# A change to a kernel

A Trainium2 kernel in Tile. Each change is traced through the code before it is run; then its result is given, and at the end why.

## The inputs

From the reference program:

~~~python
kernel_name = 'mk_seq_postln_d1_jaxref_r4_ce2c85'
~~~

The reference program's inputs, by name, type and shape:

~~~text
L0_attn_x: float32 [1, 4096, 256]
L0_attn_W_in: float32 [1024, 256]
L0_attn_W_conv: float32 [512, 1, 4]
L0_attn_b_conv: float32 [512]
L0_attn_W_dt: float32 [512, 512]
L0_attn_b_dt: float32 [512]
L0_attn_W_B: float32 [16, 512]
L0_attn_W_C: float32 [16, 512]
L0_attn_A_log: float32 [512, 16]
L0_attn_W_out: float32 [256, 512]
L0_ffn_router_weight: float32 [32, 256]
L0_ffn_e_score_bias: float32 [32]
L0_ffn_gate_up_proj: float32 [32, 256, 256]
L0_ffn_down_proj: float32 [32, 256, 128]
L0_ffn_shared_gate_w: float32 [256, 256]
L0_ffn_shared_up_w: float32 [256, 256]
L0_ffn_shared_down_w: float32 [256, 256]
~~~

## The kernel

This version passes the check below. Parts that the changes do not touch are left out, as marked.

~~~python
from contextlib import ExitStack
import concourse.bass as bass
import concourse.tile as tile
from concourse import mybir
from concourse.bass import ts
from concourse.masks import make_identity
from concourse._compat import with_exitstack
F32 = mybir.dt.float32
AF = mybir.ActivationFunctionType
ALU = mybir.AluOpType
AX = mybir.AxisListType
PSUM = bass.MemoryType.PSUM
DRAM = bass.MemoryType.DRAM
P = 128
T = 512
NB = T // P
EPS = 1e-5
NORM_MIN = 1e-12
TOP_K = 6
BIG = 1610612736.0
I32 = mybir.dt.int32
PAD = -1.2345678e33
GONE = -3.0e38
def alive(gen):
    try:
        next(gen)
    except StopIteration:
        return False
    return True
def rounds(k):
    for _ in range(k):
        yield
def beside(gens, gap):
    gens, going, wait = list(gens), [], 0
    while gens or going:
        going = [g for g in going if alive(g)]
        if gens and wait <= 0:
            g = gens.pop(0)
            wait = gap
            if alive(g):
                going.append(g)
        wait -= 1
        if gens or going:
            yield
# ... lines 45 to 57 left out
    router_t: bass.AP,
    score_bias: bass.AP,
    gate_up_t: bass.AP,
    down_t: bass.AP,
    sh_gate_t: bass.AP,
    sh_up_t: bass.AP,
    sh_down_t: bass.AP,
    out: bass.AP,
):
    nc = tc.nc
    L, D = x.shape
    KD = D // P
    DI = w_dt_t.shape[0]
    M = DI // P
    G = M // 2
    NS = a_log.shape[1]
    TAPS = w_conv.shape[1]
    H = TAPS - 1
    SIZES = [T] * (L // T)
    NC = len(SIZES)
    AT = [sum(SIZES[:c]) for c in range(NC + 1)]
    E = router_t.shape[1]
    IS = sh_gate_t.shape[1]
    NSH = IS // P
    ID = D
    WT = D + 1
    RW = WT + E
    LANES = 3
    AHEAD = 2
    BANKS = 3
    MORE = 5
    SLOTS = L * TOP_K // P + E - 1
    SLOTS += SLOTS % 2
    DUMMY = float(SLOTS * P)
    QC = -(-SLOTS // P)
    full = [max(0, (AT[c + 1] * TOP_K // P - (E - 1)) // 2 * 2) for c in range(NC)]
    full[NC - 1] = SLOTS
    def blocks(c):
        return SIZES[c] // P
    const = ctx.enter_context(tc.tile_pool(name="const", bufs=1))
    stat = ctx.enter_context(tc.tile_pool(name="stat", bufs=1))
    q1 = ctx.enter_context(tc.tile_pool(name="q1", bufs=1))
    q2 = ctx.enter_context(tc.tile_pool(name="q2", bufs=2))
    dram = ctx.enter_context(tc.tile_pool(name="dram", bufs=2, space=DRAM))
    dr1 = ctx.enter_context(tc.tile_pool(name="dr1", bufs=1, space=DRAM))
    ps_m = ctx.enter_context(tc.tile_pool(name="ps_m", bufs=BANKS, space=PSUM))
# ... lines 104 to 106 left out
    def room():
        while held[0] >= len(pools):
            yield
    def bank(name):
        held[0] += 1
        turn[0] += 1
        return pools[turn[0] % len(pools)].tile([P, T], F32, tag="mm", name=name)
    def free():
        held[0] -= 1
    live = {}
    def take(tag, n):
        while live.get(tag, 0) >= n:
            yield
        live[tag] = live.get(tag, 0) + 1
    def give(tag):
        live[tag] -= 1
    threads = []
    apart_from = [False]
    def step():
        threads[:] = [g for g in threads if alive(g)]
    def drain(*gens):
        while any(g in threads for g in gens):
            step()
    ident = const.tile([P, P], F32, tag="ident", name="ident")
    make_identity(nc, ident)
    def normalize(rows, name):
        n = len(rows)
        mv = stat.tile([P, 16, 2], F32, tag="mv", name=f"mv_{name}", bufs=2)[:, :n]
        for b, row in enumerate(rows):
            st = stat.tile([P, 6], F32, tag="bn", name=f"bn_{name}_{b}", bufs=2)
            nc.vector.bn_stats(st, row)
            nc.vector.bn_aggr(mv[:, b, :], st)
        rstd = stat.tile([P, 16], F32, tag="rstd", name=f"rstd_{name}", bufs=2)[:, :n]
# ... lines 140 to 144 left out
        shift = stat.tile([P, 16], F32, tag="shift", name=f"shift_{name}", bufs=2)[:, :n]
# ... lines 146 to 153 left out
    def load_expert_constants():
        nc.sync.dma_start(rw, router_t.rearrange("(k p) e -> p k e", p=P))
        nc.sync.dma_start(sbias, score_bias.partition_broadcast(P))
        nc.sync.dma_start(sg_w, sh_gate_t.rearrange("(k p) i -> p k i", p=P))
        nc.sync.dma_start(su_w, sh_up_t.rearrange("(k p) i -> p k i", p=P))
        nc.sync.dma_start(sd_w, sh_down_t.rearrange("(k p) d -> p k d", p=P))
        nc.vector.tensor_scalar_mul(sd_w, sd_w, 0.5)
    rw = const.tile([P, KD, E], F32, tag="rw", name="rw")
    sbias = const.tile([P, E], F32, tag="sbias", name="sbias")
    sg_w = const.tile([P, KD, IS], F32, tag="sg_w", name="sg_w")
    su_w = const.tile([P, KD, IS], F32, tag="su_w", name="su_w")
    sd_w = const.tile([P, NSH, D], F32, tag="sd_w", name="sd_w")
    ones = const.tile([P, P], F32, tag="ones", name="ones")
    nc.vector.memset(ones, 1.0)
    upto = const.tile([P, P], F32, tag="upto", name="upto")
    nc.gpsimd.affine_select(
        upto, ones, pattern=[[1, P]], compare_op=ALU.is_ge, fill=0.0,
        base=0, channel_multiplier=-1,
    )
    rows_i = const.tile([P, L // P + 1], I32, tag="rows_i", name="rows_i")
    nc.gpsimd.iota(rows_i, pattern=[[P, L // P + 1]], base=0, channel_multiplier=1)
    place_i = const.tile([P, QC], I32, tag="place_i", name="place_i")
    nc.gpsimd.iota(place_i, pattern=[[P * P, QC]], base=0, channel_multiplier=P)
    place = const.tile([P, QC], F32, tag="place", name="place")
    nc.vector.tensor_copy(place, place_i)
    expert_i = const.tile([P, E], I32, tag="expert_i", name="expert_i")
    nc.gpsimd.iota(expert_i, pattern=[[1, E]], base=0, channel_multiplier=0)
    expert_no = const.tile([P, E], F32, tag="expert_no", name="expert_no")
    nc.vector.tensor_copy(expert_no, expert_i)
    rows_f = const.tile([P, L // P + 1], F32, tag="rows_f", name="rows_f")
    nc.vector.tensor_copy(rows_f, rows_i)
    blank = const.tile([P, RW], F32, tag="blank", name="blank")
    nc.vector.memset(blank, 0.0)
    nc.vector.tensor_copy(blank[:, ID : ID + 1], rows_f[:, L // P : L // P + 1])
    run = const.tile([P, E], F32, tag="run", name="run")
    given = const.tile([P, E], F32, tag="given", name="given")
    done = const.tile([P, E], F32, tag="done", name="done")
    opened = const.tile([P, E], F32, tag="opened", name="opened")
    total = const.tile([P, 2], F32, tag="total", name="total")
    lst = const.tile([P, 2, QC], F32, tag="lst", name="lst")
    for t in (run, given, done, opened, total, lst):
        nc.vector.memset(t, 0.0)
    between = const.tile([P, 1], F32, tag="between", name="between")
    xs = dr1.tile([(SLOTS + 1) * P, RW], F32, tag="xs", name="xs")
    acc = [dr1.tile([L + P, D], F32, tag=f"acc{i}", name=f"acc_{i}") for i in range(LANES)]
    def bound(c):
        return AT[c + 1] * TOP_K // P + E - 1 if c < NC - 1 else SLOTS + 1
    cleared_for = []
    def blanked(lo, hi, c):
        for j in range(lo, hi, 4):
            k = min(j + 4, hi)
            i = nc.sync.dma_start(
                xs[j * P : k * P, :].rearrange("(j p) f -> p j f", p=P),
                blank.unsqueeze(1).to_broadcast([P, k - j, RW]),
            )
            for v in puts + reads:
                tc.declare_no_dep(i.ins, v, reason="tiles not begun")
            cleared_for.append((c, i.ins))
            yield
    def cleared():
        for i in range(LANES):
            for lo in range(0 if i else L, L + P, T):
                hi = min(lo + T, L + P)
                nc.sync.dma_start(
                    acc[i][lo:hi, :].rearrange("(j p) f -> p j f", p=P),
                    blank[:, :D].unsqueeze(1).to_broadcast([P, (hi - lo) // P, D]),
                )
                yield
# ... lines 222 to 224 left out
    def prepare(c):
        nb, Tc = blocks(c), SIZES[c]
        row = row_of[c]
        x1T = q1.tile([P, KD, T], F32, tag="x1T", name=f"x1T_{c}")
        prob = stat.tile([P, NB, E], F32, tag="prob", name=f"prob_{c}")[:, :nb]
        mask = stat.tile([P, NB, E], F32, tag="mask", name=f"mask_{c}")[:, :nb]
        hms = []
        x1T_of[c], hms_of[c] = x1T, hms
        def turned(k):
            yield from room()
            pt = bank(f"pt_{c}_{k}")
            for b in range(nb):
                nc.tensor.transpose(pt[:, ts(b, P)], row[:, b, ts(k, P)], ident)
            yield
            nc.scalar.copy(x1T[:, k, :Tc], pt[:, :Tc])
            free()
        yield from beside([turned(k) for k in range(KD)], 1)
        nc.scalar.copy(
            row[:, :nb, ID : ID + 1],
            rows_f[:, AT[c] // P : AT[c] // P + nb].unsqueeze(2),
        )
        yield
# ... lines 247 to 249 left out
        for b in range(nb):
            for k in range(KD):
                nc.tensor.matmul(
                    lg[:, b, :], x1T[:, k, ts(b, P)], rw[:, k, :],
                    start=(k == 0), stop=(k == KD - 1),
                )
        yield
        yield
        mx = stat.tile([P, NB], F32, tag="mx", name=f"mx_{c}")[:, :nb]
# ... lines 259 to 264 left out
        sm = stat.tile([P, NB], F32, tag="sm", name=f"sm_{c}")[:, :nb]
        nc.vector.tensor_reduce(sm, prob, AX.X, ALU.add)
        nc.vector.reciprocal(sm, sm)
        nc.vector.tensor_mul(prob, prob, sm.unsqueeze(2).to_broadcast([P, nb, E]))
        score = stat.tile([P, NB, E + 2], F32, tag="score", name=f"score_{c}")[:, :nb]
        left = stat.tile([P, NB, E + 2], F32, tag="left", name=f"left_{c}")[:, :nb]
        top = stat.tile([P, NB, 8], F32, tag="top", name=f"top_{c}")[:, :nb]
# ... lines 272 to 283 left out
        sm = stat.tile([P, NB], F32, tag="psm", name=f"psm_{c}")[:, :nb]
        nc.vector.tensor_reduce(sm, prob, AX.X, ALU.add)
        nc.vector.tensor_scalar(sm, sm, NORM_MIN, 2.0, ALU.max, ALU.mult)
        nc.vector.reciprocal(sm, sm)
# ... lines 288 to 291 left out
        def shared(i):
            yield from room()
            pg = bank(f"spg_{c}_{i}")
            for k in range(KD):
                nc.tensor.matmul(
                    pg[:, :Tc], sg_w[:, k, ts(i, P)], x1T[:, k, :Tc],
                    start=(k == 0), stop=(k == KD - 1),
                )
            yield
            gt = q1.tile([P, T], F32, tag="sg", name=f"sg_{c}_{i}")[:, :Tc]
            nc.scalar.activation(gt, pg[:, :Tc], AF.Tanh, scale=0.5)
            yield
            hm = q2.tile([P, T], F32, tag="shm", name=f"shm_{c}_{i}")[:, :Tc]
            nc.vector.scalar_tensor_tensor(hm, gt, 1.0, pg[:, :Tc], ALU.add, ALU.mult)
            free()
            yield from room()
            pu = bank(f"spu_{c}_{i}")
            for k in range(KD):
                nc.tensor.matmul(
                    pu[:, :Tc], su_w[:, k, ts(i, P)], x1T[:, k, :Tc],
                    start=(k == 0), stop=(k == KD - 1),
                )
            yield
            yield
            nc.vector.tensor_mul(hm, hm, pu[:, :Tc])
            free()
            hms.append(hm)
        for i in range(NSH):
            yield from shared(i)
        for h in range(nb // 2):
# ... lines 322 to 324 left out
            for b in range(2):
                for i in range(NSH):
                    nc.tensor.matmul(
                        po[:, b, :], hms[i][:, ts(2 * h + b, P)], sd_w[:, i, :],
                        start=(i == 0), stop=(i == NSH - 1),
                    )
            yield
            yield
            base = q1.tile([P, T], F32, tag="sg", name=f"base_{c}_{h}")
# ... lines 334 to 336 left out
            yield from rounds(3)
            lo = AT[c] + 2 * h * P
            i = nc.sync.dma_start(
                acc[0][lo : lo + 2 * P, :].rearrange("(b p) d -> p b d", p=P), base
# ... lines 341 to 343 left out
    def ranked(c, mask):
        nb = blocks(c)
        at = stat.tile([P, NB, 8], I32, tag="at", name=f"at_{c}")[:, :nb]
        def sm_tile(what, shape=None):
            return stat.tile(shape or [P, E], F32, tag=what, name=f"{what}_{c}")
        before = sm_tile("before", [P, NB, E])[:, :nb]
# ... lines 350 to 389 left out
        def wide(t):
            return t.unsqueeze(1).to_broadcast([P, nb, E])
# ... lines 392 to 413 left out
        nc.vector.scalar_tensor_tensor(
            base, base, -DUMMY, fstart, ALU.add, ALU.subtract
        )
        nc.vector.scalar_tensor_tensor(first, part, 0.0, delta, ALU.is_gt, ALU.mult)
        hot, one, val = (sm_tile(w, [P, QC, E]) for w in ("hot", "one", "val"))
        for q in range(QC):
# ... lines 420 to 427 left out
            nc.vector.scalar_tensor_tensor(
                val[:, q, :], base, at_q, hot[:, q, :], ALU.add, ALU.mult
            )
        def wide_q(t):
            return t.unsqueeze(1).to_broadcast([P, QC, E])
        nc.vector.tensor_mul(one, one, wide_q(first))
        nc.vector.tensor_add(val, val, one)
        nc.vector.tensor_mul(hot, hot, wide_q(expert_no))
        got = sm_tile("got", [P, 2, QC])
        nc.vector.tensor_reduce(got[:, 0, :], val, AX.X, ALU.add)
        nc.vector.tensor_reduce(got[:, 1, :], hot, AX.X, ALU.add)
        nc.vector.tensor_add(lst, lst, got)
        li = stat.tile([P, 2, QC], I32, tag="li", name=f"li_{c}")
# ... lines 441 to 443 left out
        nc.vector.scalar_tensor_tensor(
            moved, end, -float(P), opened, ALU.add, ALU.subtract
        )
        nc.vector.scalar_tensor_tensor(moved, new, 0.0, moved, ALU.is_gt, ALU.mult)
# ... lines 448 to 453 left out
        order = dram.tile([2, QC * P], I32, tag="order", name=f"order_{c}")
# ... lines 455 to 457 left out
    def copies(c, at):
        row, n = row_of[c], 0
        for b in range(blocks(c)):
            for k in range(TOP_K):
                yield
                n += 1
                if n % 3 == 0 and c < NC - 2:
                    yield
                while apart_from[0] and c < NC - 2:
                    yield
                if apart_from[0]:
                    nc.gpsimd.memset(between, 0.0)
                apart_from[0] = True
                i = nc.gpsimd.indirect_dma_start(
                    out=xs,
                    out_offset=bass.IndirectOffsetOnAxis(ap=at[:, b, k : k + 1], axis=0),
# ... lines 474 to 484 left out
                puts_of.setdefault(c, []).append(i.ins.name)
        copied.add(c)
    order_of, values, pair_of = {}, {}, []
    def behind_puts(ins, c):
# ... lines 489 to 495 left out
        for name in puts_of[c]:
            tc.add_manual_dep(
# ... lines 498 to 501 left out
    def loaded(c, j, weights):
        if (j - (full[c - 1] if c else 0)) % 4 == 0:
            n = min(4, full[c] - j)
            v = [
                nc.values_load_multi_w_load_instructions(
                    order_of[c][w : w + 1, j : j + n],
                    engines=[mybir.EngineType.SP]
                    + ([mybir.EngineType.PE] if w and weights is None else []),
                    min_val=0, max_val=most,
                    skip_runtime_bounds_check_because="the lists hold rows and experts",
# ... lines 512 to 518 left out
        xt = q2.tile([P, 2, D + 1], F32, tag="xt", name=f"xt_{j}", bufs=3)
        wt = q2.tile([P, 2], F32, tag="wt", name=f"wt_{j}", bufs=8)
        gu, dn = [], []
        for i in range(2):
# ... lines 523 to 535 left out
            t = weights.tile([P, KD, 2 * P], F32, tag="gu", name=f"gu_{j + i}", bufs=6)
# ... lines 537 to 540 left out
            t = weights.tile([P, D], F32, tag="dn", name=f"dn_{j + i}", bufs=8)
            nc.sync.dma_start(t, down_t[bass.ds(e, 1), :, :].rearrange("o p d -> p (o d)"))
            dn.append(t)
        return xt, wt, gu, dn
    def turned_rows(j, xt):
        yield from take("xsT", 2)
# ... lines 547 to 549 left out
        for i in range(2):
            for k in range(KD):
                nc.tensor.transpose(pt4[:, i, k, :], xt[:, i, ts(k, P)], ident)
        yield
        xT = q2.tile([P, 2, KD, P], F32, tag="xsT", name=f"xsT_{j}")
        nc.scalar.copy(xT.rearrange("p i k t -> p (i k t)"), pt)
        free()
        no = q2.tile([P, 2], I32, tag="no", name=f"no_{j}", bufs=8)
        nc.scalar.copy(no, xt[:, :, D])
        turned_out.add(j)
        yield
        return xT, no
    def added(j, po, wt, no, behind):
        tag, n = ("ytl", 4) if behind else ("yt", 2)
        yield from take(tag, n)
        yt = (f3 if behind else q2).tile([P, 2, D], F32, tag=tag, name=f"{tag}_{j}", bufs=n)
# ... lines 566 to 569 left out
        for i in range(2):
            yield
            apart_from[0] = False
            a = nc.gpsimd.indirect_dma_start(
                out=acc[(j + i) % LANES],
                out_offset=bass.IndirectOffsetOnAxis(ap=no[:, i : i + 1], axis=0),
                in_=yt[:, i, :],
                in_offset=None,
                compute_op=ALU.add,
            )
            adds.append(a.ins)
        give(tag)
    def pair(j, xt, wt, gu, dn):
# ... lines 583 to 585 left out
        for h in range(2):
            for i in range(2):
                for k in range(KD):
                    nc.tensor.matmul(
                        pg[:, h, i, :], gu[i][:, k, ts(h, P)], xT[:, i, k, :],
                        start=(k == 0), stop=(k == KD - 1),
                    )
# ... lines 593 to 595 left out
        gt = q2.tile([P, 2, P], F32, tag="gt", name=f"gt_{j}")
        nc.scalar.activation(gt, pg[:, 0, :, :], AF.Tanh, scale=0.5)
        yield
        hm = q2.tile([P, 2, P], F32, tag="hm", name=f"hm_{j}")
        nc.vector.scalar_tensor_tensor(gt, gt, 1.0, pg[:, 0, :, :], ALU.add, ALU.mult)
        nc.vector.tensor_mul(hm, gt, pg[:, 1, :, :])
        free()
# ... lines 603 to 611 left out
    def tiles(items):
        st, going, begun = {}, [], [0]
        def begin(upto):
            while begun[0] < upto:
                k = begun[0]
                begun[0] += 1
                one = pair if items[k][2] else pair_of[0]
                going.append(one(items[k][1], *st.pop(k)))
                threads.append(going[-1])
                yield from rounds(4 if items[k][2] else 3)
        for i, (c, j, own) in enumerate(items):
            weights = qw if own else None
            if not own and not stored:
                yield from begin(i)
                while not stored:
                    yield
            if c not in copied:
                yield from begin(i)
                while c not in copied:
                    yield
                if c >= NC - 2:
                    yield from rounds(4)
            if weights is not None:
                yield from take("dn", 4)
            while i > 2 and items[i - 3][1] not in turned_out:
                yield
            st[i] = yield from loaded(c, j, weights)
            yield from begin(i + 1 - AHEAD)
            if i < AHEAD:
                yield from rounds(4)
        yield from begin(len(items))
        while any(g in threads for g in going):
            yield
    def stage(c):
        own = c < NC - 2
        return [(c, j, own) for j in range(full[c - 1] if c else 0, full[c], 2)]
    GU = KD * 2 * P
    fw = ctx.enter_context(tc.tile_pool(name="fw", bufs=1))
    wall = fw.tile([P, E, GU + D], F32, tag="wall", name="wall")
    place_in = wall.rearrange("p e i -> p (e i)")
    used = [0]
    def cut(*shape):
        n = 1
        for v in shape:
            n *= v
        t = place_in[:, used[0] : used[0] + n]
        used[0] += n
        assert used[0] <= E * (GU + D)
        if len(shape) == 2:
            return t.rearrange("p (a b) -> p a b", b=shape[1])
        if len(shape) == 3:
            return t.rearrange("p (a b c) -> p a b c", b=shape[1], c=shape[2])
        return t
    def experts():
        return used[0] // (GU + D)
    taps = cut(M, TAPS, P)
    w_dt = cut(M, DI)
    scratch = cut(M, T)
    xin = cut(M, H + T)
    odd = (NC - 1) % 2
    us, dts, xTs = [None, None], [None, None], [None, None]
    us[1 - odd], dts[1 - odd], xTs[1 - odd] = cut(M, T), cut(M, T), cut(KD, T)
    bc_all = cut(T)
    READY = [experts()]
    w_in = cut(KD, 2 * DI)
    xTs[odd] = cut(KD, T)
    READY.append(experts())
    us[odd], dts[odd] = cut(M, T), cut(M, T)
    READY.append(experts())
    z_all = cut(NB, DI)
    w_out = cut(M, D)
    READY.append(E)
    stored, scanned, gated, z_done, rows_in = [], [], set(), set(), set()
    def walls():
        free_at = (
            lambda: True, lambda: NC - 1 in gated, lambda: scanned,
            lambda: NC - 1 in z_done,
        )
        e = 0
        for ready, until in zip(free_at, READY):
            while not ready():
                yield
            while e < until:
                nc.sync.dma_start(
                    wall[:, e, :GU].rearrange("p (k i) -> p k i", k=KD),
                    gate_up_t[e].rearrange("(k p) i -> p k i", p=P),
                )
                nc.sync.dma_start(wall[:, e, GU:], down_t[e])
                e += 1
                yield
                if not scanned:
                    yield from rounds(2)
        stored.append(True)
    qw = ctx.enter_context(tc.tile_pool(name="qw", bufs=6))
    with ExitStack() as c1:
        wp = c1.enter_context(tc.tile_pool(name="w1", bufs=1))
        p3 = c1.enter_context(tc.tile_pool(name="p3", bufs=3))
        ps_y = c1.enter_context(tc.tile_pool(name="ps_y", bufs=1, space=PSUM))
        ps_a = c1.enter_context(tc.tile_pool(name="ps_a", bufs=3, space=PSUM))
        x_in = {}
        def load_x(c):
            t = scratch.rearrange("p m t -> p (m t)")[:, : blocks(c) * D]
            t = t.rearrange("p (b d) -> p b d", d=D)
            nc.sync.dma_start(
                t, x[AT[c] : AT[c] + SIZES[c], :].rearrange("(b p) d -> p b d", p=P)
            )
            x_in[c] = t
        wcv = wp.tile([P, M, TAPS], F32, tag="wcv", name="wcv")
        nc.scalar.dma_start(wcv, w_conv.rearrange("(m p) k -> p m k", p=P))
        load_x(0)
        w_in_v = w_in_t.rearrange("(k p) o -> p k o", p=P)
        nc.sync.dma_start(w_in[:, :, :DI], w_in_v[:, :, :DI])
        bcv = wp.tile([P, M], F32, tag="bcv", name="bcv")
        bdt = wp.tile([P, M], F32, tag="bdt", name="bdt")
        with nc.allow_non_contiguous_dma(reason="two small vectors"):
            nc.scalar.dma_start(bcv, b_conv.rearrange("(m p) -> p m", p=P))
            nc.scalar.dma_start(bdt, b_dt.rearrange("(m p) -> p m", p=P))
        aneg = wp.tile([P, M, NS], F32, tag="aneg", name="aneg")
        nc.scalar.dma_start(aneg, a_log.rearrange("(m p) n -> p m n", p=P))
        w_bc = wp.tile([P, M, 2 * NS], F32, tag="w_bc", name="w_bc")
        nc.sync.dma_start(w_bc, w_bc_t.rearrange("(k p) o -> p k o", p=P))
        nc.sync.dma_start(w_dt, w_dt_t.rearrange("(k p) o -> p k o", p=P))
        nc.sync.dma_start(w_in[:, :, DI:], w_in_v[:, :, DI:])
        nc.sync.dma_start(w_out, w_out_t.rearrange("(k p) o -> p k o", p=P))
        for m in range(M):
            for k in range(TAPS):
                nc.vector.tensor_scalar_mul(taps[:, m, k, :], ident, wcv[:, m, k : k + 1])
        nc.vector.memset(xin[:, :, :H], 0.0)
        hlast = wp.tile([P, NS, M], F32, tag="hlast", name="hlast")
        nc.vector.memset(hlast, 0.0)
        zero = wp.tile([P, 1], F32, tag="zero", name="zero")
        nc.vector.memset(zero, 0.0)
        xT_of, u_of, z_of, dt_of, bcd_of, y_of = {}, {}, {}, {}, {}, {}
        b_of, c_of, du_of, h_of, hc_of = {}, {}, {}, {}, {}
        def front(c, gap):
            nb, Tc = blocks(c), SIZES[c]
            xT = xTs[c % 2]
            xT_of[c] = xT
            def turned(k):
                yield from room()
                pt = bank(f"pxt_{c}_{k}")
                for b in range(nb):
                    nc.tensor.transpose(pt[:, ts(b, P)], x_in[c][:, b, ts(k, P)], ident)
                yield
                nc.scalar.copy(xT[:, k, :Tc], pt[:, :Tc])
                free()
            yield from beside([turned(k) for k in range(KD)], 1)
            if c:
                last = SIZES[c - 1]
                nc.gpsimd.tensor_copy(xin[:, :, 0:H], xin[:, :, last : last + H])
            yield
            u = us[c % 2][:, :, :Tc]
            u_of[c] = u
            def projected(m):
                yield from room()
                px = bank(f"px_{c}_{m}")[:, :Tc]
                for k in range(KD):
                    nc.tensor.matmul(
                        px, w_in[:, k, ts(m, P)], xT[:, k, :Tc],
                        start=(k == 0), stop=(k == KD - 1),
                    )
                yield
                nc.scalar.copy(xin[:, m, H : H + Tc], px)
                free()
                yield
                yield from room()
                pv = bank(f"pv_{c}_{m}")[:, :Tc]
                for k in range(TAPS):
                    nc.tensor.matmul(
                        pv, taps[:, m, k, :], xin[:, m, k : k + Tc],
                        start=(k == 0), stop=(k == TAPS - 1),
                    )
                yield
                nc.scalar.activation(u[:, m, :], pv, AF.Identity, bias=bcv[:, m : m + 1])
                free()
            yield from beside([projected(m) for m in range(M)], gap)
            if c:
                yield from gate(c - 1)
            yield
            nc.scalar.activation(u, u, AF.Silu)
            if c:
                nc.scalar.activation(z_of[c - 1], z_of[c - 1], AF.Silu)
                gated.add(c - 1)
            yield
            yield from room()
            pb = bank(f"pb_{c}")[:, :Tc]
            for k in range(M):
                nc.tensor.matmul(
                    pb[: 2 * NS, :], w_bc[:, k, :], u[:, k, :],
                    start=(k == 0), stop=(k == M - 1),
                )
            yield
            bc = bc_all[: 2 * NS, :Tc]
            nc.scalar.copy(bc, pb[: 2 * NS, :])
            free()
            dt = dts[c % 2][:, :, :Tc]
            e = scratch[:, :, :Tc]
            dt_of[c] = dt
            def stepped(m):
                yield from room()
                pd = bank(f"pd_{c}_{m}")[:, :Tc]
                for k in range(M):
                    nc.tensor.matmul(
                        pd, w_dt[:, k, ts(m, P)], u[:, k, :],
                        start=(k == 0), stop=(k == M - 1),
                    )
                yield
                nc.scalar.activation(dt[:, m, :], pd, AF.Relu, bias=bdt[:, m : m + 1])
                nc.scalar.activation(e[:, m, :], pd, AF.Abs, bias=bdt[:, m : m + 1])
                nc.scalar.activation(e[:, m, :], e[:, m, :], AF.Exp, scale=-1.0)
                nc.scalar.add(pd, e[:, m, :], 1.0)
                yield
                yield
                nc.vector.scalar_tensor_tensor(
                    pd, pd, -1.0, e[:, m, :], ALU.add, ALU.subtract
                )
                nc.vector.tensor_sub(dt[:, m, :], dt[:, m, :], pd)
                free()
            yield
            bcd = dram.tile([2 * NS, T], F32, tag="bcd", name=f"bcd_{c}")[:, :Tc]
            nc.sync.dma_start(bcd, bc)
            bcd_of[c] = bcd
            yield from beside([stepped(m) for m in range(M)], gap)
            for two in range(0, M, 2):
                yield
                while held[0] > len(pools) - 2:
                    yield
                lns = [bank(f"ln_{c}_{m}")[:, :Tc] for m in (two, two + 1)]
                for m, ln in zip((two, two + 1), lns):
                    nc.scalar.activation(ln, e[:, m, :], AF.Ln, bias=1.0)
                yield
                for m, ln in zip((two, two + 1), lns):
                    yield
                    nc.vector.tensor_add(ln, ln, dt[:, m, :])
                    nc.vector.tensor_mul(u[:, m, :], u[:, m, :], ln)
                    nc.scalar.copy(dt[:, m, :], ln)
                    free()
            if c + 1 < NC:
                yield from rounds(4)
                load_x(c + 1)
        def gate(c):
            while c - 1 not in z_done and c:
                yield
            z = z_all[:, : blocks(c)]
            z_of[c] = z
            def projected(b):
                yield from room()
                pz = bank(f"pz_{c}_{b}")
                for k in range(KD):
                    nc.tensor.matmul(
                        pz, xT_of[c][:, k, ts(b, P)], w_in[:, k, DI:],
                        start=(k == 0), stop=(k == KD - 1),
                    )
                yield
                nc.scalar.copy(z[:, b, :], pz)
                free()
            yield from beside([projected(b) for b in range(blocks(c))], 2)
        def last_gate():
            yield from gate(NC - 1)
            yield
            nc.scalar.activation(z_of[NC - 1], z_of[NC - 1], AF.Silu)
            gated.add(NC - 1)
        def load_rows(c):
            yield from rounds(3)
            while c and c - 1 not in copied:
                yield
            yield from rounds(1)
            row_of[c] = q1.tile([P, NB, RW], F32, tag="row", name=f"row_{c}")
            nc.sync.dma_start(
                row_of[c][:, : blocks(c), :D],
                x[AT[c] : AT[c] + SIZES[c], :].rearrange("(b p) d -> p b d", p=P),
            )
            rows_in.add(c)
        def tail(c):
            nb = blocks(c)
            threads.append(load_rows(c))
            while (c, G - 1) not in multiplied:
                yield
            z = z_of[c]
            def turned(b, gts):
                yield from room()
                pg = bank(f"pgt_{c}_{b}")
                for k in range(M):
                    nc.tensor.transpose(pg[:, ts(k, P)], z[:, b, ts(k, P)], ident)
                yield
                gt = q2.tile([P, T], F32, tag="shm", name=f"gyt_{c}_{b}")
                nc.scalar.copy(gt, pg)
                free()
                gts[b] = gt
            for h in range(nb // 2):
                gts = {}
                while c not in rows_in:
                    yield
                yield from beside([turned(b, gts) for b in (2 * h, 2 * h + 1)], 1)
                yield
                yield from room()
                po = bank(f"px1_{c}_{h}").rearrange("p (b d) -> p b d", d=D)
                for b in range(2):
                    for k in range(M):
                        nc.tensor.matmul(
                            po[:, b, :], gts[2 * h + b][:, ts(k, P)], w_out[:, k, :],
                            start=(k == 0), stop=(k == M - 1),
                        )
                if h == nb // 2 - 1:
                    z_done.add(c)
                yield from rounds(3 if c < NC - 1 else 2)
                part = row_of[c][:, 2 * h : 2 * h + 2, :D]
                nc.vector.tensor_add(part, po, part)
                free()
            yield from normalize([row_of[c][:, b, :D] for b in range(nb)], f"a{c}")
            yield
            yield from prepare(c)
        def short(c):
            return SIZES[c] < T
        units = [
            (c, g, s, i) for c in range(NC) for g in range(G)
            for s in range(NS // 2 if short(c) else NS) for i in range(2)
        ]
        def state(q):
            c, g, s, i = units[q]
            return (2 * s + i, 2 * g, 2) if short(c) else (s, 2 * g + i, 1)
        def load_bc(k, which):
            if k >= len(units) // 2:
                return
            c, g, s, _ = units[2 * k]
            t = p3.tile(
# ... lines 938 to 940 left out
            if short(c):
                rows = bcd_of[c].rearrange("(s i w) t -> s w i t", i=2, w=2)[s, which]
                nc.sync.dma_start(
                    t.rearrange("p (i t) -> p i t", i=2), rows.partition_broadcast(P)
                )
            else:
                nc.sync.dma_start(
                    t, bcd_of[c][2 * s + which : 2 * s + which + 1, :].partition_broadcast(P)
                )
            (c_of if which else b_of)[k] = t
        def row_for(q, which):
            c, g, s, i = units[q]
            t = (c_of if which else b_of)[q // 2]
            if short(c):
                t = t[:, ts(i, SIZES[c])]
                return t.unsqueeze(1).to_broadcast([P, 2, SIZES[c]])
            return t
        def parts(q, t):
            return t.rearrange("p (i t) -> p i t", i=2) if short(units[q][0]) else t
        def du_at(q):
            if q >= len(units):
                return
            c = units[q][0]
            n, m, k = state(q)
            du = p3.tile([P, T], F32, tag="du", name=f"du_{q}", bufs=6)
            u = u_of[c][:, m : m + 2, :] if short(c) else u_of[c][:, m, :]
            apart_from[0] = False
            nc.gpsimd.tensor_mul(parts(q, du), u, row_for(q, 0))
            du_of[q] = du
        def exp_at(q):
            if q >= len(units):
                return
            c = units[q][0]
            n, m, k = state(q)
            Tc = SIZES[c]
            h = ps_a.tile([P, T], F32, tag="h", name=f"h_{q}")
            for i in range(k):
                nc.scalar.activation(
                    h[:, ts(i, Tc)], dt_of[c][:, m + i, :], AF.Exp,
                    scale=aneg[:, m + i, n : n + 1],
                )
            h_of[q] = h
        def joined(q):
            if q >= len(units) or not short(units[q][0]):
                return
            n, m, k = state(q)
            Tc = SIZES[units[q][0]]
            first, du = h_of[q][:, Tc : Tc + 1], du_of[q][:, Tc : Tc + 1]
            nc.scalar.activation(
                du, first, AF.Identity, bias=du, scale=hlast[:, n, m + 1 : m + 2]
            )
            nc.scalar.copy(first, zero)
        def keep(q):
            c = units[q][0]
            n, m, k = state(q)
            if c + 1 == NC:
                return
            if short(c):
                nc.scalar.copy(hlast[:, n, m : m + 2], parts(q, h_of[q])[:, :, SIZES[c] - 1])
            else:
                nc.scalar.copy(hlast[:, n, m : m + 1], h_of[q][:, T - 1 : T])
        pending, multiplied = [], set()
        def summed(q):
            c, g, s, i = units[q]
            n, m, k = state(q)
            nb = blocks(c)
            opens = s == 0 and i == 0
            closes = 2 * NS - 2 == k * (2 * s + i) if k == 2 else s == NS - 1 and i == 1
            if opens:
                y_of[c, g] = [
                    ps_y.tile([P, 2, DI // G], F32, tag=f"y{h}", name=f"y_{c}_{g}_{h}")
# ... lines 1012 to 1014 left out
            for j in range(k):
                for b in range(nb):
                    nc.tensor.matmul(
                        y_of[c, g][b // 2][:, b % 2, ts(m + j - 2 * g, P)],
                        hc[:, ts(j * nb + b, P)], ident,
                        start=(opens and j == 0 and b % 2 == 0),
                        stop=(closes and j == k - 1 and b % 2 == 1),
                        is_transpose=True,
                    )
        def multiply(c, g):
            assert c in gated
            for h, y in enumerate(y_of.pop((c, g))):
                part = z_of[c][:, 2 * h : 2 * h + 2, ts(g, DI // G)]
                nc.vector.tensor_mul(part, y, part)
            multiplied.add((c, g))
        pt = bank("warm")
        for _ in range(8):
            for b in range(NB):
                nc.tensor.transpose(pt[:, ts(b, P)], ident, ident)
        free()
        first = front(0, 1)
        blanks = blanked(0, bound(0), 0)
        threads.append(first)
        while first in threads:
            step()
            if not bcd_of:
                alive(blanks)
        nc.scalar.activation(aneg, aneg, AF.Exp)
# ... lines 1043 to 1050 left out
        load_bc(2, 1)
        load_bc(3, 0)
        exp_at(0)
        exp_at(1)
        joined(0)
        joined(1)
        load_expert_constants()
        left = {c: sum(u[0] == c for u in units) for c in range(NC)}
        for q, (c, g, s, i) in enumerate(units):
            left[c] -= 1
            if g == 0 and s == 0 and i == 0:
                mains = []
                if c == 0:
                    mains.append(blanks)
                else:
                    mains.append(tail(c - 1))
                if c == 1:
                    mains.append(cleared())
                if c + 1 < NC:
                    mains.append(front(c + 1, 3))
                else:
                    mains.append(last_gate())
                    last_tail = tail(c)
                    threads.append(last_tail)
                if 0 < c:
                    ahead = blanked(bound(c - 1), bound(c), c)
                if c == 2:
                    rest = tiles([item for c in range(NC) for item in stage(c)])
                    threads.append(rest)
                if c == NC - 1:
                    threads.append(walls())
                threads.extend(mains)
            if q % 4 == 0 and 0 < c:
                alive(ahead)
            if i == 0:
                load_bc(q // 2 + 3, 1)
            if q:
                keep(q - 1)
            exp_at(q + 2)
            du_at(q + 4)
            if i == 0:
                load_bc(q // 2 + 4, 0)
            h = h_of.pop(q) if c + 1 == NC else h_of[q]
            n, m, k = state(q)
            nc.vector.tensor_tensor_scan(
                h, h, du_of.pop(q), hlast[:, n, m : m + 1], ALU.mult, ALU.add
            )
            joined(q + 2)
            if short(c):
                step()
            hc = p3.tile([P, T], F32, tag="hc", name=f"hc_{q}", bufs=6)
# ... lines 1102 to 1113 left out
            if left[c] == 6:
                drain(*mains[c > 0 :])
            if left[c] == 0 and 0 < c:
                assert not alive(ahead)
        while pending:
            summed(pending.pop(0))
        step()
        multiply(NC - 1, G - 1)
        scanned.append(True)
    f3 = ctx.enter_context(tc.tile_pool(name="f3", bufs=3))
    pools += [ctx.enter_context(tc.tile_pool(name="ps_n", bufs=MORE, space=PSUM))] * MORE
    def through_all(j, xt, wt, es, _):
# ... lines 1126 to 1128 left out
        for i in range(2):
            for k in range(KD):
                w = wall[:, bass.ds(es[i], 1), ts(k, 2 * P)].rearrange("p o i -> p (o i)")
                nc.tensor.matmul(
                    pg[:, i].rearrange("p h t -> p (h t)"), xT[:, i, k, :], w,
# ... lines 1134 to 1137 left out
        gt = f3.tile([P, 2, P], F32, tag="gtr", name=f"gt_{j}")
        nc.scalar.activation(gt, pg[:, :, 0, :], AF.Tanh, scale=0.5)
        yield
        nc.vector.scalar_tensor_tensor(gt, gt, 1.0, pg[:, :, 0, :], ALU.add, ALU.mult)
        nc.vector.tensor_mul(gt, gt, pg[:, :, 1, :])
        free()
# ... lines 1144 to 1146 left out
        for i in range(2):
            nc.tensor.transpose(pt[:, ts(i, P)], gt[:, i, :], ident)
        yield
        hT = f3.tile([P, 2, P], F32, tag="hT", name=f"hT_{j}")
# ... lines 1151 to 1160 left out
    MANY = 4
    pair_of.append(through_all)
    def rows_of(t, b, n):
        return t[b * P : (b + n) * P, :].rearrange("(b p) d -> p b d", p=P)
    def finish(b):
        part = wall[:, b : b + MANY, :].rearrange("p e i -> p (e i)")
# ... lines 1167 to 1169 left out
        yield
        nc.gpsimd.tensor_add(part[:, 0], part[:, 0], part[:, 1])
        yield
        whole = part[:, 0]
# ... lines 1174 to 1177 left out
    def finishes():
        while rest in threads:
            yield
        yield from beside([finish(b) for b in range(0, L // P, MANY)], 1)
    threads.append(finishes())
    while threads:
        step()
def kernel(**inputs):
# ... lines 1186 to 1214 left out
    for name, v in ins.items():
        v = np.ascontiguousarray(v)
        arrays[f"in_{name}_dram"] = v
        args.append(
            nc.dram_tensor(
                f"in_{name}_dram", v.shape, _mybir.dt.from_np(v.dtype), kind="ExternalInput"
            ).ap()
        )
    shape = ins["x"].shape
    args.append(
        nc.dram_tensor(
            "out_0_dram", shape, _mybir.dt.from_np(np.dtype("float32")), kind="ExternalOutput"
        ).ap()
    )
    with _tile.TileContext(nc) as tc:
        kernel_body(tc, *args)
    r = _run(nc, [arrays], core_ids=[0])
    return r.results[0]["out_0_dram"].reshape(x.shape)
~~~

## The check

Each version is built for the chip and then run in the instruction-level simulator with its race detector on. The run must end, and the outputs must be finite and agree with the reference within bounds. A version can fail by a data race, a semaphore race, a deadlock, NaN or inf, wrong values, a read of memory that it has not written, or a refusal by the build. The simulator fills memory that was never written with NaN and refuses most reads of bytes that still belong to an earlier tile. Tile gives a tile its slot at its first write; tiles of one tag take their slots in the order in which the code first writes them, while other ready work may be reordered; a deadlock over slots is found when the kernel is built.

## Change 1, to the kernel above

~~~diff
--- before.py
+++ after.py
@@ -73,7 +73,8 @@
     NS = a_log.shape[1]
     TAPS = w_conv.shape[1]
     H = TAPS - 1
-    SIZES = [T] * (L // T)
+    SIZES = [T] * (L // T - 1) + [T // 2, T // 2]
+    FRONTS = L // T
     NC = len(SIZES)
     AT = [sum(SIZES[:c]) for c in range(NC + 1)]
     E = router_t.shape[1]
@@ -668,7 +669,7 @@
     w_dt = cut(M, DI)
     scratch = cut(M, T)
     xin = cut(M, H + T)
-    odd = (NC - 1) % 2
+    odd = (FRONTS - 1) % 2
     us, dts, xTs = [None, None], [None, None], [None, None]
     us[1 - odd], dts[1 - odd], xTs[1 - odd] = cut(M, T), cut(M, T), cut(KD, T)
     bc_all = cut(T)
@@ -710,10 +711,10 @@
         ps_a = c1.enter_context(tc.tile_pool(name="ps_a", bufs=3, space=PSUM))
         x_in = {}
         def load_x(c):
-            t = scratch.rearrange("p m t -> p (m t)")[:, : blocks(c) * D]
+            t = scratch.rearrange("p m t -> p (m t)")[:, : NB * D]
             t = t.rearrange("p (b d) -> p b d", d=D)
             nc.sync.dma_start(
-                t, x[AT[c] : AT[c] + SIZES[c], :].rearrange("(b p) d -> p b d", p=P)
+                t, x[AT[c] : AT[c] + T, :].rearrange("(b p) d -> p b d", p=P)
             )
             x_in[c] = t
         wcv = wp.tile([P, M, TAPS], F32, tag="wcv", name="wcv")
@@ -743,8 +744,14 @@
         nc.vector.memset(zero, 0.0)
         xT_of, u_of, z_of, dt_of, bcd_of, y_of = {}, {}, {}, {}, {}, {}
         b_of, c_of, du_of, h_of, hc_of = {}, {}, {}, {}, {}
+        def of_parts(t_of, c, t):
+            if c < FRONTS - 1:
+                t_of[c] = t
+                return
+            for i in range(2):
+                t_of[c + i] = t[..., ts(i, T // 2)]
         def front(c, gap):
-            nb, Tc = blocks(c), SIZES[c]
+            nb, Tc = NB, T
             xT = xTs[c % 2]
             xT_of[c] = xT
             def turned(k):
@@ -757,11 +764,10 @@
                 free()
             yield from beside([turned(k) for k in range(KD)], 1)
             if c:
-                last = SIZES[c - 1]
-                nc.gpsimd.tensor_copy(xin[:, :, 0:H], xin[:, :, last : last + H])
+                nc.gpsimd.tensor_copy(xin[:, :, 0:H], xin[:, :, T : T + H])
             yield
             u = us[c % 2][:, :, :Tc]
-            u_of[c] = u
+            of_parts(u_of, c, u)
             def projected(m):
                 yield from room()
                 px = bank(f"px_{c}_{m}")[:, :Tc]
@@ -806,7 +812,7 @@
             free()
             dt = dts[c % 2][:, :, :Tc]
             e = scratch[:, :, :Tc]
-            dt_of[c] = dt
+            of_parts(dt_of, c, dt)
             def stepped(m):
                 yield from room()
                 pd = bank(f"pd_{c}_{m}")[:, :Tc]
@@ -830,7 +836,7 @@
             yield
             bcd = dram.tile([2 * NS, T], F32, tag="bcd", name=f"bcd_{c}")[:, :Tc]
             nc.sync.dma_start(bcd, bc)
-            bcd_of[c] = bcd
+            of_parts(bcd_of, c, bcd)
             yield from beside([stepped(m) for m in range(M)], gap)
             for two in range(0, M, 2):
                 yield
@@ -846,14 +852,17 @@
                     nc.vector.tensor_mul(u[:, m, :], u[:, m, :], ln)
                     nc.scalar.copy(dt[:, m, :], ln)
                     free()
-            if c + 1 < NC:
+            if c + 1 < FRONTS:
                 yield from rounds(4)
                 load_x(c + 1)
         def gate(c):
             while c - 1 not in z_done and c:
                 yield
-            z = z_all[:, : blocks(c)]
-            z_of[c] = z
+            z = z_all
+            if c < FRONTS - 1:
+                z_of[c] = z
+            else:
+                z_of[c], z_of[c + 1] = z[:, : NB // 2], z[:, NB // 2 :]
             def projected(b):
                 yield from room()
                 pz = bank(f"pz_{c}_{b}")
@@ -865,12 +874,12 @@
                 yield
                 nc.scalar.copy(z[:, b, :], pz)
                 free()
-            yield from beside([projected(b) for b in range(blocks(c))], 2)
+            yield from beside([projected(b) for b in range(NB)], 2)
         def last_gate():
-            yield from gate(NC - 1)
-            yield
-            nc.scalar.activation(z_of[NC - 1], z_of[NC - 1], AF.Silu)
-            gated.add(NC - 1)
+            yield from gate(FRONTS - 1)
+            yield
+            nc.scalar.activation(z_all, z_all, AF.Silu)
+            gated.update((NC - 2, NC - 1))
         def load_rows(c):
             yield from rounds(3)
             while c and c - 1 not in copied:
@@ -1066,10 +1075,12 @@
                     mains.append(tail(c - 1))
                 if c == 1:
                     mains.append(cleared())
-                if c + 1 < NC:
+                if c + 1 < FRONTS:
                     mains.append(front(c + 1, 3))
+                elif c + 1 < NC:
+                    mains.append(last_gate())
+                    threads.append(walls())
                 else:
-                    mains.append(last_gate())
                     last_tail = tail(c)
                     threads.append(last_tail)
                 if 0 < c:
@@ -1077,8 +1088,6 @@
                 if c == 2:
                     rest = tiles([item for c in range(NC) for item in stage(c)])
                     threads.append(rest)
-                if c == NC - 1:
-                    threads.append(walls())
                 threads.extend(mains)
             if q % 4 == 0 and 0 < c:
                 alive(ahead)
~~~

### Trace

1. Diff, hunk by hunk.
 - `SIZES` becomes full chunks plus two of 256; `FRONTS = L // T`, so `NC = FRONTS + 1`.
 - `odd` is taken from `FRONTS`, choosing which `us`, `dts`, `xTs` are cut first out of `wall`.
 - `load_x` always loads T rows into `scratch`.
 - `of_parts` gives two halves of the last front's `u`, `dt`, `bcd` to chunks FRONTS-1 and FRONTS.
 - `front` works with nb = 4, Tc = 512; the carried columns of `xin` are `T : T + H`; the last `load_x` is bounded by `FRONTS`.
 - `gate` fills `z_all` and splits it into blocks 0-1 and 2-3; `last_gate` applies Silu to all of it and marks both chunks gated.
 - The unit loop starts `last_gate` and `walls` at chunk NC-2, and only `tail` at NC-1.

2. Indices of the fronts. Take L = 2048 as an example: FRONTS = 4, NC = 5, SIZES = 512, 512, 512, 256, 256, AT = 0, 512, 1024, 1536, 1792, 2048. Does `load_x(3)` stay inside x? It reads rows 1536 to 2047. At unit chunk 0, `front(1, 3)` starts; at chunk 2, `front(3, 3)`; at chunk 3, `c + 1 = 4` is not below FRONTS but is below 5, so the `elif` runs; at chunk 4 the `else`. Each front runs once, and `xTs[c % 2]` for c = 3 is `xTs[odd]`, which is where the later-freed region needs it.

3. Who writes the names that chunk 4 reads? `of_parts` sets `u_of[3]`, `u_of[4]`, and likewise `dt_of` and `bcd_of`; `gate(3)` sets `z_of[3]`, `z_of[4]`. `xT_of[4]` is never set, but only `gate` reads `xT_of`, with c up to 3. The halves are made before the full u is written, as views of the same bytes, so later writes through `u[:, m, :]` reach both. The slice `t[..., ts(i, T // 2)]` uses an ellipsis on an access pattern; no printed line elsewhere does so, and its support cannot be confirmed here.

4. Short units. `state` gives n = 2s+i, m = 2g, k = 2, so one 512-wide h holds two m strips of 256 columns; units per chunk drop from G·NS·2 to G·NS. First short unit: n = 0, m = 0. `exp_at` writes `h[:, ts(0, 256)]` and `h[:, ts(1, 256)]`, filling the bank. `load_bc` takes row 4s+2i+w, which equals 2n+w, the same row the long form uses. `row_for` broadcasts 256 columns over two strips, and `du_at` multiplies [P,2,256] by [P,2,256].

5. Does the scan leak from strip one into strip two? `joined` first computes du[256] = h[256]·hlast[n, m+1] + du[256], then `nc.scalar.copy(first, zero)` sets the decay to 0. The scan at column 256 is 0·state + du, the correct restart. All operands are ScalarE-legal: PSUM input, SBUF scale and bias, a 4-byte PSUM write. `du_at(q + 4)` precedes `joined(q + 2)`, so `du_of[q+2]` exists. Both joined instructions precede the scan of that unit in the code, and Tile adds the waits.

6. State between chunks. `keep(q-1)` for chunk 3 copies columns 255 and 511 into `hlast[:, n, m : m + 2]`. Chunk 4 reads that pair a whole chunk of units later. For the last unit of chunk 3, `keep` runs at the first unit of chunk 4, where `h_of[q-1]` has not been popped, because popping needs `c + 1 == NC`. Chunk 3's first units read hlast written by long units of group 0, much earlier. The value chain is closed.

7. `summed` with nb = 2. Writes go to `y_of[c, g][0][:, b, ts(j, P)]`. Only j = 0, b = 0 of the first unit carries `start`, and it clears the whole bank's bits; the other three regions find clear bits and overwrite, as the Trainium skill's PSUM page states. The last n = NS-1 satisfies `2 * NS - 2 == 2 * (2s + i)` and stops at j = 1, b = 1. The list's length and the formation of hc are in left-out lines.

8. Gating. Does `last_gate` overwrite `z_all` under a reader? `gate(3)` waits for `2 in z_done`, added after chunk 2's last transposes of z are emitted. Then four blocks and Silu are emitted, and 3 and 4 become gated. Must that precede `multiply(3, 0)`, whose `assert c in gated` would stop the build? A short group has NS units where a long one has 2·NS, but `if short(c): step()` adds a step per unit, so the steps per group match if the left-out lines step once per unit. `last_gate` also has no front work ahead of it. The exact margin sits in those lines.

9. `walls` now starts at chunk 3. Region one holds taps, w_dt, scratch, xin, the other parity's u, dt and xT, and bc_all. `drain(*mains[c > 0 :])` finished front 3 in chunk 2, and chunk 2's last u and dt reads were emitted by `du_at(q + 4)` and `exp_at(q + 2)`. Region two (w_in, xTs[odd]) waits for `NC - 1 in gated`, set only after all four projections. Region three waits for `scanned`. Region four waits for `NC - 1 in z_done`; could `tail(3)` still need w_out or z? `load_rows(4)` waits until 3 is in `copied`, which follows tail 3's use of z. That ordering closes it.

10. Constants that follow NC. `own = c < NC - 2` now makes chunk 2 a `pair` stage, with the same weight tags and takes. `copies(2)` now also pauses on `apart_from`. Could it spin for ever after the last `du_at`? It makes 4·6 = 24 puts, at most one per unit cleared by `du_at` (or two per `added`). With NS = 16 and G = 2 as an assumption, chunks 3 and 4 give 64 units. A start near the end of chunk 3 leaves about 30 clears, so it fits, though not widely; the start is in left-out code.

11. Blanking. For c = 4, `bound(3)` to SLOTS+1 is 13 or 14 tiles, four DMAs; `alive(ahead)` runs every fourth unit, eight times in 32, so `assert not alive(ahead)` holds. Puts of chunk c-1 stay below `bound(c-1)`, so the `declare_no_dep` claim still stands.

12. The `order` tag, in the DRAM pool `dram`, has one more tile. `order_2`'s readers are stage 2. Those reads depend on nothing that `order_4` produces.

13. SBUF and PSUM sums are unchanged: the `cut` shapes are the same, and no pool grows. `prepare` and `ranked` slice by nb, so nb = 2 narrows their operands; the printed loops `range(nb // 2)` run once.

14. Weighing. No certain fault was found. The riskiest new access is the early `walls` write over us and dts; it is closed by `lambda: scanned` and by the `odd` line. What remains is the ellipsis slice and the step budget of step 8 and step 10. The forecast is a pass.

Verdict before the run: it passes the check (chance of passing: 72 in 100).

### Result

The version passed the check.

## Why change 1 passed

A near version produced NaN or inf:

~~~text
NonfiniteError: dt.float32@wall_125_set+11276:[[24576, 128], [1, 256]]_acted has 15658 nonfinite elements, 47.784423828125%
~~~

From that version to this one:

~~~diff
--- before.py
+++ after.py
@@ -670,5 +670,5 @@
     scratch = cut(M, T)
     xin = cut(M, H + T)
-    odd = (NC - 1) % 2
+    odd = (FRONTS - 1) % 2
     us, dts, xTs = [None, None], [None, None], [None, None]
     us[1 - odd], dts[1 - odd], xTs[1 - odd] = cut(M, T), cut(M, T), cut(KD, T)
~~~

The risk lies in the scan inputs of the last front, which share memory with the expert weights. `walls()` starts at chunk `NC - 2`, its first region is free from the start (`lambda: True`), and that region holds `us[1 - odd]` and `dts[1 - odd]`. The last front is `FRONTS - 1`, so `odd = (FRONTS - 1) % 2` puts its u and dt in the region that waits for `scanned`.

With `NC = FRONTS + 1`, the near version's `(NC - 1) % 2` flips the parity, and the weights land on a dt still to be read. Its message fits. The row length 24576 equals E·(GU + D) for D = 256 and E = 32, and with DI = 512 and four taps the early dt starts at 2048 + 2048 + 2048 + 2060 + 2048 = 10252. The named offset 11276 is 1024 further on, which is m = 2, columns 0 to 255. That is the operand of `exp_at` for chunk `NC - 2` in group 1. Expert 14's `down_t` part begins at 14·768 + 512 = 11264 and covers most of those bytes. Why those values give non-finite results is not printed.

Tile tracks dependencies and keeps accesses to the same bytes in the order in which the code writes them, so a read that the code writes after the DMA gets the weights. In the earlier kernel NC equalled `L // T`, so both formulas agreed.

On a chip. No chip run of this version is shown, and a pass in the simulator leaves that open.

The trace in hindsight. Steps 9 and 14 decided it: step 14 names the early `walls` write and closes it with "`lambda: scanned` and by the `odd` line", which is the line the near version lacks. Step 2 had already matched the last front's parity to `odd`. The pass settles the ellipsis slice of step 3, the gating margin of step 8, and the put budget of step 10 for this shape. Steps 7, 8 and 10 rested partly on left-out lines, and L = 2048 and NS = 16 were assumed values.

To carry over. When a change splits a chunk so that the consumers outnumber the producers, recompute every parity that picks a buffer from the producer count, and check that the buffer of the last producer lies outside memory that is reused early.
